# A change to a kernel

A Trainium2 kernel in raw Bass. Each change is traced through the code before it is run; then its result is given, and at the end why.

## The inputs

The reference program's inputs, by name, type and shape:

~~~text
L0_attn_x: float32 [8, 256, 128]
L0_attn_wq_sem: float32 [128, 64]
L0_attn_wk_sem: float32 [128, 64]
L0_attn_wq_geo: float32 [128, 64]
L0_attn_wk_geo: float32 [128, 64]
L0_attn_wv: float32 [128, 128]
L0_attn_wo: float32 [128, 128]
L0_attn_k_sem_null: float32 [64]
L0_attn_k_geo_null: float32 [64]
L0_attn_v_null: float32 [128]
L0_ffn_attn_norm_w: float32 [128]
L0_ffn_ffn_norm_w: float32 [128]
L0_ffn_qkv_w: float32 [128, 1536]
L0_ffn_qkv_b: float32 [1536]
L0_ffn_proj_w: float32 [1024, 128]
L0_ffn_proj_b: float32 [128]
L0_ffn_attn_sink: float32 [16]
L0_ffn_gate_w: float32 [128, 32]
L0_ffn_gate_b: float32 [32]
L0_ffn_W_up: float32 [32, 128, 256]
L0_ffn_W_down: float32 [32, 128, 128]
~~~

## The kernel

This version passes the check below. Parts that the changes do not touch are left out, as marked.

~~~python
import math
from contextlib import ExitStack
import numpy as np
import concourse.bass as bass
from concourse import mybir
ACT = mybir.ActivationFunctionType
ALU = mybir.AluOpType
AX = mybir.AxisListType
F32 = mybir.dt.float32
F32R = mybir.dt.float32r
BF16 = mybir.dt.bfloat16
U32 = mybir.dt.uint32
I32 = mybir.dt.int32
BATCH, T, D = 8, 256, 128
P = 128
TILES = BATCH * T // P
# ... lines 17 to 22 left out
HD = 4
VD = 8
E, TOPK, DFF = 32, 4, 128
# ... lines 26 to 28 left out
ROUNDS = BATCH // 2
UNITS = 2 * 2 * 4
# ... lines 31 to 34 left out
assert TOKENS * TOPK // P + E - 1 <= NBLOCKS
# ... lines 36 to 63 left out
T_ONE = T_IOTA16 + TILES
# ... lines 65 to 70 left out
def shape_constants():
# ... lines 72 to 80 left out
    ffn = rotary(angle, DH ** -0.5, sign) + rotary(angle, 1.0, sign)
# ... lines 82 to 86 left out
    mid = rotary(angle, HD ** -0.5, sign) + rotary(angle, 1.0, sign)
# ... lines 88 to 92 left out
    sixteen = np.tile(np.arange(TILES, dtype=f32) * P, (P, 1))
    table = np.concatenate(ffn + mid + [np.eye(P, dtype=f32), head, iota, blocks, part, region, sixteen,
# ... lines 95 to 98 left out
    before = (query < key).astype(f32)
# ... lines 100 to 106 left out
    def at(self, name, value):
        return self.sems[name], value + self.past[name]
ATTENTION_SIGNALS = dict(
# ... lines 110 to 115 left out
    base_ready=(1, 0), x1_ready=(2, 2), square_ready=(2, 0), rms_step=(4, 0), h2_ready=(2, 0), h2T_ready=(2, 0),
    gate_step=(10, 0), pick_step=(8, 0), pick_ready=(2, 0), picked=(2, 0), place_step=(8, 0),
    top_shift=(2, 0), top_exp=(2, 0), sent0=(32, 0), sent1=(32, 0), sent2=(32, 0), sent3=(32, 0), placed=(2, 0),
    gathered0=(0, 64), gathered1=(0, 64), combined=(0, 8), settled=(0, 1), )
PRIMED = ("exp_done", "pT_ready", "pT1_ready", "yraw_ready", "scores_full", "x1_ready", "place_step", "picked", "placed")
# ... lines 121 to 124 left out
HOLD_US = dict(turn_x=(0.6, 1.0), rope=(1.6, 1.5), value=(0.6, 2.5), null=(0.4, 0.8), weigh=(1.0, 1.0), result=(0.3, 16.5),
               turn_p0=(0.65, 1.5), turn_p1=(0.65, 4.0), turn_r=(0.4, 2.5), project=(2.0, 1.0), turn_h=(0.4, 2.0),
               gate=(0.3, 0.8), place=(0.3, 0.8))
# ... lines 128 to 135 left out
class Frame:
    def __init__(self, now, steps, weigh):
        self.now, self.steps, self.weigh = now, steps, weigh
    def unit(self, lag):
        for k, s in self.now:
            if lag <= s < UNITS + lag:
                return k, s - lag
        return None
class Layer:
    def __init__(self, ffn, signals):
        self.ffn, self.signals = ffn, signals
        self.ropes = QB + KB if ffn else 2
        self.width = DH if ffn else VD
        self.values = KV * DH if ffn else P
        self.lag = lag = 1 if ffn else 2
        self.blocks = ["k0", "q0", "q1", "k1"] + [f"q{n}" for n in range(2, QB)] if ffn else ["k0", "q0"]
        rope = [("rope", i) for i in range(self.ropes)]
        value = [("value", 0), ("value", 1)]
        self.front = [("turn_x", 0)] + (rope[:8] + value[:1] + rope[8:] + value[1:] if ffn else
                                        rope + value + [("null", 0), ("null", 1)])
        at = [4, 5, 5, 6, 6, 6, 7, 8, 9, 9, 10, 10, 10] if ffn else [4, 5, 5, 6, 6, 7, 7]
# ... lines 157 to 163 stand in the diff
                steps[4 * lt + 13].append((0, "gate", lt))
                steps[4 * lt + 16].append((0, "place", lt))
        for ahead in (1, 2):
            for step, slot in zip(self.front, at):
                steps[8 * (ahead - 1) + slot].append((ahead,) + step)
        self.plan = []
        self.now, self.until, self.last = 0.0, [0.0] * SIDE, [None] * SIDE
        self.side = [self.bank_for(kind, self.freed_by(0, 0, kind, arg)) for kind, arg in self.front]
        self.turned, self.result = {}, {}
        n = len(self.front)
        for f in range(UNITS * (ROUNDS - 1) + self.slots):
            now = [(k, f - UNITS * k) for k in range(ROUNDS) if 0 <= f - UNITS * k < self.slots]
            todo = [(k, step) for k, s in now for step in steps[s] if not step[0] or 2 * k + step[0] < BATCH]
            frame = Frame(now, [], None)
            todo.sort(key=lambda what: (what[1][0] == 0, what[1][1] == "place"))
            todo = todo[0:1] + sorted(todo[1:], key=lambda what: (what[1][1] == "place", what[1][0] != 0))
            self.now = max(self.now + SCORES_US, FRAME_US * f)
            for k, step in todo[0:1]:
                n = self.step(frame, k, step, n)
            if frame.unit(lag + 1):
                k, s = frame.unit(lag + 1)
                if ffn:
                    frame.weigh = n
                    self.side.append(self.bank_for("weigh", ("yraw_ready", UNITS * k + s + 1)))
# ... lines 188 to 190 left out
            if frame.unit(lag):
                k, s = frame.unit(lag)
                self.turned[k, s] = [self.bank_for("turn_p0", ("pT_ready", UNITS * k + s + 1))]
                if s // 4 % 2:
                    self.turned[k, s].append(
                        self.bank_for("turn_p1", ("pT1_ready", UNITS // 2 * k + 4 * (s // 8) + s % 4 + 1)))
            for k, step in todo[1:]:
                n = self.step(frame, k, step, n)
            self.plan.append(frame)
        assert n == BATCH * ATTENTION_SIGNALS["misc_full"][0 if ffn else 1]
    def step(self, frame, k, step, n):
        ahead, kind, arg = step
        frame.steps.append((k, step, n))
        self.side.append(self.bank_for(kind, self.freed_by(k, 2 * k + ahead, kind, arg)))
# ... lines 205 to 212 left out
    def freed_by(self, k, b, kind, arg):
# ... lines 214 to 221 left out
        if kind == "turn_r":
# ... lines 223 to 229 left out
        return "place_step", 4 * (4 * k + arg) + 1
def build(nc, x, table, masks, ffn_w, mid_w, columns, rows, w_up, w_down, out):
# ... lines 232 to 237 left out
    with ExitStack() as ctx:
# ... lines 239 to 245 left out
        xr = sb("xr", [P, TILES * D])
# ... lines 247 to 303 left out
        idxf = sb("idxf", [P, TOPK])
        experts_of = sb("experts_of", [P, TILES, TOPK])
        place_of = sb("place_of", [P, TILES, TOPK])
        ntop = sb("ntop", [P, 1])
        etop = sb("etop", [P, TOPK])
        esum = sb("esum", [P, 1])
        wtop = sb("wtop", [P, TILES, TOPK])
        picks = sb("picks", [P, TOPK, E])
# ... lines 312 to 314 left out
        picked = sb("picked", [P, E], BF16)
        earlier = sb("earlier", [P, E], BF16)
        rank = sb("rank", [P, E])
        ranks = sb("ranks", [P, TOPK, E])
        place = sb("place", [P, TOPK])
        row_at = sb("row_at", [P, 4, TOPK], U32)
        first_at = sb("first_at", [P, E])
        matched = sb("matched", [P, 4 * TOPK, E])
        moved = sb("moved", [P, 4 * TOPK])
        answer_at = sb("answer_at", [P, TILES, TOPK], U32)
        answer = sb("answer", [P, 2, 2, TOPK, D])
        nb_more = sb("nb_more", [E, TILES])
# ... lines 327 to 337 left out
        last_answers = shared[:, 0:TILES * TOPK * D].rearrange("p (t k d) -> p t k d", t=TILES, k=TOPK)
# ... lines 339 to 346 left out
        loaded_third = sem("loaded_third")
        cleared = sem("cleared")
        permuted = sem("permuted")
        pads_zero = sem("pads_zero")
        tail_gathered = [sem(f"tail_gathered{n}") for n in range(TILES)]
        tail_step = sem("tail_step")
        blanked = [sem(f"blanked{n}") for n in range(4)]
        prep = sem("prep")
        phase_done = sem("phase_done")
        stored = sem("stored")
        mid_sems = {s: sem(f"mid_{s}") for s, n in ATTENTION_SIGNALS.items() if n[1]}
        ffn_sems = {s: sem(f"ffn_{s}") for s, n in ATTENTION_SIGNALS.items() if n[0]}
        expert_sems = {s: sem(f"expert_{s}") for s in EXPERT_SIGNALS}
        layers = [Layer(True, Signals(ffn_sems, {s: primed(s) for s in ffn_sems})),
                  Layer(False, Signals(mid_sems, {s: primed(s) for s in mid_sems})),
                  Layer(True, Signals(ffn_sems, {s: primed(s) + int(BATCH * ATTENTION_SIGNALS[s][0])
                                                 for s in ffn_sems}))]
# ... lines 364 to 382 stand in the diff
        def take(L, steps, front_step, tail_step):
            for k, (ahead, kind, arg), use in steps:
                misc = side_of(L, use)
                if ahead:
                    front_step(2 * k + ahead, ahead % 2, misc, use, kind, arg)
                else:
                    tail_step(k, misc, use, kind, arg)
        def first_front(L, front_step):
            for n, (kind, arg) in enumerate(L.front):
                front_step(0, 0, side_of(L, n), n, kind, arg)
        def at_slot(frame, slots):
            for k, s in frame.now:
                for n, slot in enumerate(slots):
                    if s == slot:
                        yield k, n
        def ahead_at(frame, slot):
            for k, s in frame.now:
# ... lines 400 to 402 left out
        def fetches_at(frame):
            for k, s in frame.now:
                if k < ROUNDS - 1:
# ... lines 406 to 427 left out
        def _(sp):
# ... lines 429 to 452 left out
            load(stream[:, 4:TILES, :], tokens[:, 4:TILES, :], loaded_third)
# ... lines 454 to 458 left out
            def attention(L):
                if L.ffn:
                    if L is layers[0]:
                        sp.dma_start(routed[E * REGION:XROWS, :].rearrange("(p r) d -> p (r d)", p=P),
                                     nothing[:, 0:D]).then_inc(pads_zero, 16)
                S = L.signals
                def spread_rows(k, lt):
                    tile, par = 4 * k + lt, lt % 2
                    turn = 2 * k + lt // 2
                    sp.wait_ge(*S.at("rT_ready", tile + 1))
                    if later(k) or lt > 1:
                        sp.wait_ge(*S.at(f"r_loaded{par}", (32 if L.ffn else 16) * turn))
                    if L.ffn:
                        sp.dma_start(turned[par], rT[:, par, 0:P]).then_inc(S[f"rT_stored{par}"], 16)
                    else:
                        sp.dma_start(turned_both[par], rT[:, par, :].unsqueeze(1).broadcast_to([H, VD, 2 * P]))\
                            .then_inc(S[f"rT_stored{par}"], 16)
                    sp.wait_ge(*S.at(f"rT_stored{par}", 16 * (turn + 1)))
                    if later(k) or lt > 1:
                        sp.wait_ge(*S.at("yT_ready", tile - 1))
                    if L.ffn:
                        for side in range(2):
                            rows_of = turned[par].rearrange("(g s n) q -> s g (n q)", s=2, n=2)[side]
                            sp.dma_start(spread[DH * side:DH * side + DH, par, :].rearrange("p (g c) -> p g c", g=G),
                                         rows_of.unsqueeze(0).broadcast_to([DH, G, 2 * P]))\
                                .then_inc(S[f"r_loaded{par}"], 16)
                    else:
                        sp.dma_start(spread[:, par, 0:2 * P], turned_both[par].rearrange("h d q -> (h d) q"))\
                            .then_inc(S[f"r_loaded{par}"], 16)
                def load_experts(e, down):
                    W = moe[layers.index(L) // 2]
                    two = slice(e, e + 2)
                    if down:
                        sp.dma_start(by_expert[:, two, 2 * DFF:EW], w_down[two].rearrange("e f d -> f e d"))\
                            .then_inc(W["w_loaded"], 16)
                    else:
                        sp.dma_start(by_expert[:, two, 0:2 * DFF], w_up[two].rearrange("e d f -> d e f"))\
# ... lines 496 to 502 stand in the diff
                body()
            def experts(number):
                S = moe[number]
                L = layers[2 * number]
                for n in range(4):
                    sp.wait_ge(*L.signals.at(f"sent{n}", BATCH * 32))
                sp.wait_ge(pads_zero, 16)
                sp.wait_ge(*S.at("plan_step", 7))
                def store(g):
                    sp.wait_ge(*S.at("y_ready", g + 1))
                    sp.dma_start(answers[P * GROUP * g:P * GROUP * (g + 1), :].rearrange("(b p) d -> p b d", p=P),
                                 ey[:, g % YSLOTS, :, :]).then_inc(S[f"y_stored{g % YSLOTS}"], 16)
                for g in range(NGROUPS):
                    blocks = range(BY_POOL, GROUP)
                    rows = [sp.value_load(block_rows[0:1, GROUP * g + b:GROUP * g + b + 1], min_val=0,
                                          max_val=XROWS - P) for b in blocks]
                    if g >= XSLOTS:
                        sp.wait_ge(*S.at("x_full", g - XSLOTS + 1))
                    for b, at in zip(blocks, rows):
                        sp.dma_start(rows_in[:, g % XSLOTS, b, :], routed[bass.ds(at, P), :])\
                            .then_inc(S[f"x_loaded{g % XSLOTS}"], 16)
                    if g >= XSLOTS:
                        store(g - XSLOTS)
                for g in range(NGROUPS - XSLOTS, NGROUPS):
                    store(g)
            sp.wait_ge(cleared, 1)
            program(sp, attention, experts)
# ... lines 530 to 535 left out
        def _(pe):
            pe.wait_ge(loaded_first, 16 * LOADS[0])
            pe.wait_ge(prep, 16)
            def attention(L):
                S = L.signals
# ... lines 541 to 543 left out
                def front_step(b, par, misc, use, kind, i):
# ... lines 545 to 558 left out
                    elif kind == "value":
                        if not later(b) and L is layers[0]:
# ... lines 561 to 568 left out
                def tail_step(k, misc, use, kind, arg):
# ... lines 570 to 572 left out
                    if kind == "turn_r":
# ... lines 574 to 584 left out
                    elif kind == "turn_h":
                        pe.wait_ge(*S.at("h2_ready", tile + 1))
# ... lines 587 to 590 left out
                    elif kind == "place":
                        pe.wait_ge(*S.at("pick_ready", tile + 1))
                        pe.matmul(misc[:, 0:E], mk[:, B_BEFORE:B_BEFORE + P], picked[:, :], start=True, stop=False)
                        last = pe.matmul(misc[:, 0:E], mk[:, B_ONE:B_ONE + P], earlier[:, :], start=False, stop=True)
                    last.then_inc(S["misc_full"], 1)
                def ffn_scores(k, s, half):
# ... lines 597 to 599 left out
                    if half == 0:
                        if later(k) or s > 1:
                            pe.wait_ge(*S.at("exp_done", UNITS * k + s - 1))
# ... lines 603 to 617 left out
                def mid_scores(k, s, half):
                    b, j, lt, g = 2 * k + s // 8, s // 8, s // 4, s % 4
                    if half == 0:
                        if later(k) or s > 1:
                            pe.wait_ge(*S.at("exp_done", UNITS * k + s - 1))
# ... lines 623 to 646 left out
                def turn_probs(k, s):
                    lt = s // 4
                    pe.wait_ge(*S.at("exp_done", UNITS * k + s + 1))
# ... lines 650 to 656 left out
                def weigh(k, s, use):
                    b, j, lt, g = 2 * k + s // 8, s // 8, s // 4, s % 4
                    pe.wait_ge(*S.at("pT_ready", UNITS * k + s + 1))
# ... lines 660 to 685 left out
                def body():
                    for frame in L.plan:
                        if frame.unit(0):
                            k, s = frame.unit(0)
                            scores(k, s, 0)
                        take(L, frame.steps[0:1], front_step, tail_step)
                        if frame.unit(0):
                            scores(k, s, 1)
                        if frame.unit(L.lag + 1):
                            k, s = frame.unit(L.lag + 1)
                            use = frame.weigh
                            weigh(k, s, use)
                        if frame.unit(L.lag):
                            k, s = frame.unit(L.lag)
                            turn_probs(k, s)
                        take(L, frame.steps[1:], front_step, tail_step)
                body()
# ... lines 703 to 708 stand in the diff
                pe.matmul(ps[0:E, BANK_HT, 0:NBLOCKS], mk[0:E, B_UPTO:B_UPTO + E], nb[:, 0:NBLOCKS],
                          start=True, stop=True)
                pe.matmul(ps[:, BANK_XT, 256:256 + E], nb[:, :], mk[0:E, B_BEFORE:B_BEFORE + E],
                          start=True, stop=True).then_inc(S["end_full"], 1)
                pe.wait_ge(*S.at("end_step", 2))
                pe.matmul(ps[:, BANK_Y, 0:2 * NBLOCKS], ones, chosen[:, :, :].rearrange("e a b -> e (a b)"),
                          start=True, stop=True).then_inc(S["plan_full"], 1)
                pe.wait_ge(*S.at("plan_step", 7))
                pe.wait_ge(*S.at("w_loaded", 16 * E))
                def offset(g, b):
                    c = GROUP * g + b
                    return pe.value_load(block_w[0:1, c:c + 1], min_val=0, max_val=(E - 1) * EW)
                def turn_rows(g):
                    pe.wait_ge(*S.at(f"x_loaded{g % XSLOTS}", 16 * (GROUP - BY_POOL) * (g // XSLOTS + 1)))
                    pe.wait_ge(*S.at(f"x_pooled{g % XSLOTS}", 16 * BY_POOL * (g // XSLOTS + 1)))
                    if g >= 1:
                        pe.wait_ge(*S.at("xT_ready", g))
# ... lines 726 to 728 left out
                def ups(g, at, ahead):
# ... lines 730 to 732 left out
                    for b in range(GROUP):
# ... lines 734 to 736 left out
                        if ahead is not None and b in (1, 3):
                            ahead.append(offset(g + 1, b // 2))
# ... lines 739 to 758 left out
                for g in range(NGROUPS + 1):
# ... lines 760 to 765 left out
                    if more:
                        at[g + 2].append(offset(g + 2, 2))
                    if g < NGROUPS:
                        turn_h(g)
                    if more:
                        at[g + 2].append(offset(g + 2, 3))
                    if g >= 1:
                        downs(g - 1, at[g - 1])
            program(pe, attention, experts)
        @block.vector
        def _(dve):
# ... lines 777 to 781 left out
            dve.memset(earlier[:, :], 0.0).then_inc(prep, 1)
# ... lines 783 to 800 left out
            def attention(L):
                S = L.signals
# ... lines 803 to 806 left out
                def moments(b):
# ... lines 808 to 810 left out
                    dve.tensor_scalar(powers[:, 0, :], mv[:, :, 1], EPS, None, ALU.add).then_inc(S["pow_ready"], 1)
                    if L.ffn:
                        dve.tensor_scalar(powers[:, 1, :], mv[:, :, 1], 1.0 + EPS, EPS * EPS, ALU.mult, ALU.add)\
# ... lines 814 to 829 left out
                def front_step(b, par, misc, use, kind, i):
                    if kind == "rope":
# ... lines 832 to 844 left out
                        for n, to in enumerate((rot_a, rot_b)):
                            src, angle = misc[:, n * T:(n + 1) * T], tb[:, t0 + n * T:t0 + (n + 1) * T]
                            if L.ffn:
# ... lines 848 to 850 left out
                                last = dve.scalar_tensor_tensor(to[:, i % 2, :], src, bias, angle, ALU.add, ALU.mult)
# ... lines 852 to 854 left out
                        if L.ffn and is_key:
# ... lines 856 to 858 left out
                            dve.tensor_tensor(keyT[:, par, kb, :], rot_a[:, i % 2, :], rot_b[:, i % 2, :], ALU.add)\
                                .then_inc(S["k_ready"], 1)
                    elif kind == "value":
# ... lines 862 to 864 left out
                        if L.ffn:
                            dve.tensor_tensor(v[:, par, i, :], misc[:, 0:KV * DH], row[:, R_BV:R_BV + KV * DH],
                                              ALU.add).then_inc(S["v_ready"], 1)
# ... lines 868 to 881 left out
                def row_max(k, s):
                    lt, g = s // 4, s % 4
                    dve.wait_ge(*S.at("scores_full", UNITS * k + s + 1))
                    dve.tensor_reduce(top1[:, s % 2, :], score_view(L, s, lt), AX.X, ALU.max, negate=True)\
                        .then_inc(S["rowmax"], 1)
                    dve.wait_ge(*S.at("rowmax", UNITS * k + s + 1))
                    dve.tensor_tensor(shift[:, lt % 2, 4 * g:4 * g + 4], top1[:, s % 2, :],
                                      negated(lt)[:, 4 * g:4 * g + 4], ALU.min).then_inc(S["shift_ready"], 1)
                def copy_pT(k, s):
                    dve.wait_ge(*S.at("pT_full", UNITS * k + s + 1))
                    dve.tensor_copy(pT[:, s % 2, 0, :], ps[:, BANK_SIDE + L.turned[k, s][0][0], :]).then_inc(S["pT_ready"], 1)
                def sink_shift(k, lt):
                    dve.wait_ge(*S.at("shift_ready", UNITS * k + 4 * lt + 4))
                    dve.tensor_tensor(sshift[:, lt % 2, :], shift[:, lt % 2, :], negated(lt), ALU.subtract)\
                        .then_inc(S["sink_shift"], 1)
                def normaliser(k, lt):
                    tile = 4 * k + lt
                    dve.wait_ge(*S.at("exp_done", UNITS * k + 4 * lt + 4))
                    dve.wait_ge(*S.at("sink_exp", tile + 1))
                    dve.tensor_tensor(by_head(denom[:, lt % 2, :]), by_head(total[:, lt % 2, :]),
                                      rows_by_head(L, sexp[:, lt % 2, :]), ALU.add)\
# ... lines 903 to 907 left out
                def tail_step(k, misc, use, kind, arg):
                    if kind not in ("project", "gate", "place"):
# ... lines 910 to 914 left out
                    if kind == "project" and L.ffn:
                        dve.tensor_tensor(x1[:, :], misc[:, 0:D], base[:, lt // 2, lt % 2, :], ALU.add)\
                            .then_inc(S["x1_ready"], 1)
                        dve.wait_ge(*S.at("x1_ready", tile + 1))
                        dve.scalar_tensor_tensor(xt, x1[:, :], 0.5, xt, ALU.mult, ALU.add)
                    elif kind == "project":
                        dve.tensor_tensor(xt, misc[:, 0:D], xt, ALU.add).then_inc(S["x1_ready"], 1)
                    elif kind == "gate":
                        G0 = 5 * tile
                        dve.wait_ge(*S.at("place_step", 4 * tile))
                        dve.tensor_tensor(gl[:, :], misc[:, 0:E], row[:, R_GB:R_GB + E], ALU.add)\
# ... lines 926 to 933 left out
                        dve.tensor_copy(idxf[:, :], idx[:, 0:TOPK]).then_inc(S["gate_step"], 1)
                        dve.wait_ge(*S.at("gate_step", G0 + 4))
                        shape = [P, TOPK, E]
# ... lines 937 to 939 left out
                    elif kind == "place":
                        G0 = 4 * tile
                        shape = [P, TOPK, E]
                        dve.wait_ge(*S.at("pick_step", 4 * tile + 4))
                        dve.tensor_tensor(rank[:, :], misc[:, 0:E], tb[:, T_BASE:T_BASE + E], ALU.add)\
                            .then_inc(S["place_step"], 1)
                        dve.wait_ge(*S.at("place_step", G0 + 1))
                        dve.tensor_tensor(ranks[:, :, :], picks[:, :, :], rank[:, :].unsqueeze(1).broadcast_to(shape),
                                          ALU.mult).then_inc(S["place_step"], 1)
                        dve.wait_ge(*S.at("place_step", G0 + 2))
                        dve.wait_ge(*S.at("placed", tile))
                        dve.tensor_reduce(place[:, :], ranks[:, :, :], AX.X, ALU.add).then_inc(S["place_step"], 1)
                        dve.wait_ge(*S.at("place_step", G0 + 3))
                        if later(k):
                            dve.wait_ge(*S.at(f"sent{lt}", 64 * k))
                        dve.tensor_copy(row_at[:, lt, :], place[:, :]).then_inc(S["place_step"], 1)
                def combine(b, par):
                    dve.wait_ge(*S.at(f"gathered{par}", 64 * (b - par) + 128))
                    for n in range(TOPK):
                        for t in range(2):
# ... lines 960 to 963 left out
                            dve.scalar_tensor_tensor(xt, answer[:, par, t, n, :], w, xt, ALU.mult, ALU.add)\
# ... lines 965 to 974 left out
                first_front(L, front_step)
                if L is layers[0]:
                    dve.wait_ge(loaded_third, 16 * LOADS[2])
                    dve.wait_ge(loaded_second, 16 * LOADS[1])
                def body():
                    for frame in L.plan:
                        take(L, frame.steps[0:1], front_step, tail_step)
                        if frame.unit(0):
                            k, s = frame.unit(0)
                            row_max(k, s)
                        for kk, lt in at_slot(frame, (4, 8, 12, 16)):
                            sink_shift(kk, lt)
                        for b, par in ahead_at(frame, 1 if L.ffn else 2):
                            moments(b)
                        if frame.unit(L.lag):
                            k, s = frame.unit(L.lag)
                            copy_pT(k, s)
# ... lines 992 to 998 stand in the diff
                                combine(b, par)
                            statistics(b)
                            dve.wait_ge(*S.at("stats", 2 * b + 2))
                body()
            def experts(number):
                S = moe[number]
                count = ps[0:E, BANK_XT, 0:NBLOCKS]
                end = ps[0:E, BANK_HT, 0:NBLOCKS]
                plan = ps[:, BANK_Y, 0:2 * NBLOCKS].rearrange("p (a b) -> p a b", a=2)
                block = tb[:, T_CID:T_CID + NBLOCKS]
                dve.wait_ge(*S.at("count_full", 1))
                dve.memset(earlier[:, :], 0.0)
                dve.tensor_tensor(nb_more[:, :], count[:, 0:TILES], tb[0:E, T_IOTA16:T_IOTA16 + TILES], ALU.is_gt)\
                    .then_inc(S["nb_step"], 1)
                dve.wait_ge(*S.at("nb_step", 1))
                dve.tensor_reduce(nb_one[:, :], nb_more[:, :], AX.X, ALU.add).then_inc(S["nb_step"], 1)
                dve.wait_ge(*S.at("nb_step", 2))
# ... lines 1016 to 1026 left out
                dve.scalar_tensor_tensor(block_row[:, :], block, 0.0, plan[:, 1, :], ALU.add, ALU.subtract)\
# ... lines 1028 to 1034 left out
                dve.scalar_tensor_tensor(region_row[:, :], plan[:, 0, :], float(REGION), block_row[:, :],
                                         ALU.mult, ALU.add).then_inc(S["plan_step"], 1)
# ... lines 1037 to 1039 left out
                dve.tensor_scalar(rows_at[:, :], region_row[:, :], float(E * REGION), tb[:, T_PART:T_PART + 1],
                                  ALU.min, ALU.add).then_inc(S["plan_step"], 1)
# ... lines 1042 to 1055 left out
                def find_answers(q, step):
                    tiles = slice(4 * q, 4 * q + 4)
                    shape = [P, 4 * TOPK, E]
                    if step == 0:
                        if q:
                            dve.wait_ge(*S.at("at_step", 3 * q))
                        mine = experts_of[:, tiles, :].rearrange("p t k -> p (t k)")
                        dve.tensor_tensor(matched[:, :, :], iota.unsqueeze(1).broadcast_to(shape),
                                          mine.unsqueeze(2).broadcast_to(shape), ALU.is_equal)\
                            .then_inc(S["at_step"], 1)
                    elif step == 1:
                        dve.wait_ge(*S.at("at_step", 3 * q + 1))
                        dve.tensor_tensor(matched[:, :, :], matched[:, :, :],
                                          first_at[:, :].unsqueeze(1).broadcast_to(shape), ALU.mult)\
                            .then_inc(S["at_step"], 1)
                    elif step == 2:
                        dve.wait_ge(*S.at("at_step", 3 * q + 2))
                        if q:
                            dve.wait_ge(*S.at("at_ready", q))
# ... lines 1075 to 1080 stand in the diff
                for g in range(NGROUPS):
                    gated(g)
                    if 4 <= g < 20:
                        find_answers((g - 4) // 4, (g - 4) % 4)
                    copy_h(g)
                if number:
                    for b in range(BATCH):
                        for t in range(2):
                            dve.wait_ge(tail_gathered[2 * b + t], 16 * TOPK)
                        for n in range(TOPK):
                            for t in range(2):
                                tile = 2 * b + t
                                if n:
                                    dve.wait_ge(tail_step, 8 * b + 2 * n + t - 1)
                                xt = xr[:, tile * P:(tile + 1) * P]
                                last = dve.scalar_tensor_tensor(xt, last_answers[:, tile, n, :], wtop[:, tile, n:n + 1],
                                                                xt, ALU.mult, ALU.add)
                                last.then_inc(tail_step, 1)
            program(dve, attention, experts)
        @block.scalar
        def _(act):
# ... lines 1102 to 1111 left out
            def attention(L):
                S = L.signals
# ... lines 1114 to 1121 left out
                def exps(k, s):
                    lt, g = s // 4, s % 4
                    act.wait_ge(*S.at("shift_ready", UNITS * k + s + 1))
# ... lines 1125 to 1133 left out
                def copy_pT1(k, s):
                    act.wait_ge(*S.at("pT_full", UNITS * k + s + 1))
# ... lines 1136 to 1150 left out
                def tail_step(k, misc, use, kind, arg):
                    lt = arg
                    tile = 4 * k + lt
                    if kind == "turn_r":
# ... lines 1155 to 1167 left out
                    elif kind == "gate":
                        act.wait_ge(*S.at("top_shift", tile + 1))
                        act.activation(etop[:, :], top8[:, 0:TOPK], ACT.Exp, bias=ntop[:, :], accum_out=esum[:, :])\
                            .then_inc(S["top_exp"], 1)
                first_front(L, front_step)
                def blank_next(k, lt):
                    if k:
                        act.wait_ge(blanked[lt], 16 * k)
                    to = routed[0:E * REGION, :].rearrange("(e t r) d -> t e (r d)", e=E, t=TILES)
                    to = to[4 * k + lt:4 * k + lt + 1].rearrange("o e (c n) -> (o e) c n", n=BLANK)
                    act.dma_start(to, nothing[0:E, :].unsqueeze(1).broadcast_to([E, STRIPE // BLANK, BLANK]))\
                        .then_inc(blanked[lt], 16)
                def body():
                    for frame in L.plan:
                        if L is layers[0]:
                            for k, lt in at_slot(frame, (2, 6, 10, 14)):
                                blank_next(k, lt)
                        take(L, frame.steps[0:1], front_step, tail_step)
# ... lines 1186 to 1196 left out
                        for kk, lt in at_slot(frame, (4, 8, 12, 16)):
                            sink_exp(kk, lt)
# ... lines 1199 to 1201 left out
                        take(L, frame.steps[1:], front_step, tail_step)
                body()
            def experts(number):
                S = moe[number]
                def copy_x(g):
                    act.wait_ge(*S.at("x_full", g + 1))
                    if g >= 2:
                        act.wait_ge(*S.at("up_full", g - 1))
                    act.activation(eT[:, g % 2, :, :], ps[:, BANK_XT, :].rearrange("p (b d) -> p b d", b=GROUP),
                                   ACT.Copy, scale=col[:, C_W2:C_W2 + 1]).then_inc(S["xT_ready"], 1)
                def silu(g):
                    act.wait_ge(*S.at("up_full", g + 1))
                    if g >= 2:
                        act.wait_ge(*S.at("h_ready", g - 1))
                    up = ps[:, BANK_UP + 2 * (g % 2):BANK_UP + 2 * (g % 2) + 2, :]\
                        .rearrange("p a (b f) -> p (a b) f", b=2)
                    act.activation(sg[:, g % 2, :, :], up[:, :, DFF:2 * DFF], ACT.Silu).then_inc(S["sg_ready"], 1)
                def copy_y(g):
                    act.wait_ge(*S.at("y_full", g + 1))
                    if g >= YSLOTS:
                        act.wait_ge(*S.at(f"y_stored{g % YSLOTS}", 16 * (g // YSLOTS)))
                    act.activation(ey[:, g % YSLOTS, :, :], ps[:, BANK_Y + g % 2, :].rearrange("p (b d) -> p b d", b=GROUP),
                                   ACT.Copy, scale=0.5).then_inc(S["y_ready"], 1)
                copy_x(0)
                copy_x(1)
                silu(0)
                for g in range(NGROUPS + 1):
                    if g + 2 < NGROUPS:
                        copy_x(g + 2)
                    if g + 1 < NGROUPS:
                        silu(g + 1)
                    if g >= 1:
                        copy_y(g - 1)
            program(act, attention, experts)
        @block.gpsimd
        def _(pool):
# ... lines 1238 to 1240 left out
            def attention(L):
                S = L.signals
                def front_step(b, par, misc, use, kind, i):
                    if kind == "rope" and L.ffn and L.blocks[i][0] == "q":
# ... lines 1245 to 1247 left out
                        pool.tensor_tensor(qT[:, par, block_of(L, i), :], rot_a[:, i % 2, :], rot_b[:, i % 2, :], ALU.add)\
                            .then_inc(S["q_ready"], 1)
                    if kind == "rope" and not L.ffn:
# ... lines 1251 to 1253 left out
                        if i == 0:
                            pool.tensor_tensor(kT[:, :], rot_a[:, 0, :], rot_b[:, 0, :], ALU.add)\
                                .then_inc(S["kT_ready"], 1)
                        else:
                            pool.tensor_tensor(qT[:, par, 0, :], rot_a[:, 1, :], rot_b[:, 1, :], ALU.add)\
                                .then_inc(S["q_ready"], 1)
                def residual_base(b, par):
# ... lines 1261 to 1263 left out
                    for t in range(2):
                        last = pool.tensor_tensor(base[:, par, t, :], xn[:, t, :], row[:, R_PB:R_PB + D], ALU.add)
# ... lines 1266 to 1283 left out
                def rms_norm(k, lt):
                    tile = 4 * k + lt
                    pool.wait_ge(*S.at("square_ready", tile + 1))
                    pool.tensor_tensor(msq_eps[:, :], msq[:, :], eps[:, :], ALU.add).then_inc(S["rms_step"], 1)
# ... lines 1288 to 1292 left out
                        pool.wait_ge(*S.at(f"sent{lt}", 64 * k))
                    pool.tensor_tensor(row_out[:, lt, :], x1[:, :], rms[:, 0:1].broadcast_to([P, D]), ALU.mult)\
                        .then_inc(S["h2_ready"], 1)
                def pick(k, lt):
                    tile = 4 * k + lt
                    step = 4 * tile
                    pool.wait_ge(*S.at("top_exp", tile + 1))
                    pool.tensor_tensor(rsum[:, :], esum[:, :], minus_one[:, :], ALU.pow)\
                        .then_inc(S["pick_step"], 1)
                    pool.wait_ge(*S.at("gate_step", 5 * tile + 5))
                    pool.tensor_tensor(pairs[:, :, :], picks[:, 0:2, :], picks[:, 2:4, :], ALU.add)\
                        .then_inc(S["pick_step"], 1)
                    pool.wait_ge(*S.at("pick_step", step + 2))
                    if later(k) or lt > 0:
                        pool.wait_ge(*S.at("picked", tile))
                    pool.tensor_tensor(picked[:, :], pairs[:, 0, :], pairs[:, 1, :], ALU.add)\
                        .then_inc(S["pick_ready"], 1)
                    pool.tensor_copy(experts_of[:, tile:tile + 1, :].rearrange("p t k -> p (t k)"), idxf[:, :])\
# ... lines 1311 to 1328 stand in the diff
                def normalise(k, lt):
                    tile, par = 4 * k + lt, lt % 2
                    turn = 2 * k + lt // 2
                    n = H * DH if L.ffn else P
                    y, r = yraw[:, par, 0:n], spread[:, par, 0:n]
                    pool.wait_ge(*S.at(f"r_loaded{par}", (32 if L.ffn else 16) * (turn + 1)))
                    pool.wait_ge(*S.at("yraw_ready", UNITS * k + 4 * lt + 4 if L.ffn else tile + 1))
                    pool.wait_ge(*S.at("x1_ready", tile))
                    if not L.ffn:
                        pool.tensor_tensor(nully[:, :], spread[:, par, P:2 * P], null_v[:, 0:1].broadcast_to([P, P]), ALU.mult)\
                            .then_inc(S["null_step"], 1)
                        pool.wait_ge(*S.at("null_step", 2 * tile + 1))
                        pool.tensor_tensor(y, y, nully[:, :], ALU.add).then_inc(S["null_step"], 1)
                        pool.wait_ge(*S.at("null_step", 2 * tile + 2))
                    pool.tensor_tensor(yT[:, 0:n], y, r, ALU.mult).then_inc(S["yT_ready"], 1)
                def fetch(c, par, part):
                    for j in part:
                        t, n = j // TOPK, j % TOPK
# ... lines 1347 to 1356 left out
                first_front(L, front_step)
                if not L.ffn:
                    for g in range(G):
                        spread_keys(0, 0, g)
                        fetch(1, 1, range(2 * g, 2 * g + 2))
                def body():
                    for frame in L.plan:
                        for kk, lt in at_slot(frame, [4 * lt + 9 for lt in range(4)]):
                            normalise(kk, lt)
                        for b, par in ahead_at(frame, 2):
                            root(b)
                        if L.ffn:
                            for b, par in ahead_at(frame, 6):
                                residual_base(b, par)
                        take(L, frame.steps, front_step, tail_step)
                        if L.ffn:
                            for kk, lt in at_slot(frame, (11, 15, 19, 23)):
# ... lines 1374 to 1382 stand in the diff
                                    spread_keys(b, par, g)
                            for c, par, j in fetches_at(frame):
                                if j == 0:
                                    pool.wait_ge(*S.at("combined", 8 * (c - 1)))
                                fetch(c, par, (j,))
                if L is layers[0]:
                    pool.wait_ge(loaded_second, 16 * LOADS[1])
                body()
            def experts(number):
                S = moe[number]
                L = layers[2 * number]
                for n in range(4):
                    pool.wait_ge(*L.signals.at(f"sent{n}", BATCH * 32))
                pool.wait_ge(pads_zero, 16)
                pool.wait_ge(*S.at("plan_step", 7))
                for g in range(NGROUPS):
                    for b in range(BY_POOL):
                        c = GROUP * g + b
                        if g >= XSLOTS and b == 0:
                            pool.wait_ge(*S.at("x_full", g - XSLOTS + 1))
                        pool.indirect_dma_start(
                            rows_in[:, g % XSLOTS, b, :], None, routed,
                            bass.IndirectOffsetOnAxis(rows_at[:, c:c + 1], 0)).then_inc(S[f"x_pooled{g % XSLOTS}"], 16)
                if number:
                    for n in range(YSLOTS):
                        pool.wait_ge(*S.at(f"y_stored{n}", 16 * (NGROUPS // YSLOTS)))
                    pool.wait_ge(*S.at("at_ready", 4))
                    pool.wait_ge(*S.at("y_full", NGROUPS))
                    for tile in range(TILES):
                        for n in range(TOPK):
                            pool.indirect_dma_start(
                                last_answers[:, tile, n, :], None, answers,
                                bass.IndirectOffsetOnAxis(answer_at[:, tile, n:n + 1], 0))\
                                .then_inc(tail_gathered[tile], 16)
            program(pool, attention, experts)
# ... lines 1418 to 1452 left out
~~~

## The check

Each version is built for the chip and then run in the instruction-level simulator with its race detector on. The run must end, and the outputs must be finite and agree with the reference within bounds. A version can fail by a data race, a semaphore race, a deadlock, NaN or inf, wrong values, a read of memory that it has not written, or a refusal by the build. The simulator fills memory that was never written with NaN and refuses most reads of bytes that still belong to an earlier tile.

## Change 1, to the kernel above

~~~diff
--- before.py
+++ after.py
@@ -157,7 +157,7 @@
         self.slots = UNITS + (17 if ffn else 7)
         steps = [[] for _ in range(self.slots)]
         for lt in range(4):
-            steps[4 * lt + 6].append((0, "turn_r", lt))
+            steps[4 * lt + (5 if ffn and lt == 3 else 6)].append((0, "turn_r", lt))
             steps[4 * lt + 10].append((0, "project", lt))
             if ffn:
                 steps[4 * lt + 12].append((0, "turn_h", lt))
@@ -364,19 +364,16 @@
         moe = [Signals(expert_sems, {s: 0 for s in expert_sems}), Signals(expert_sems, EXPERT_SIGNALS)]
         LOADS = 15, 11, 5
         ENGINES = 5
-        PHASES = ("ffn0", "experts0", "mid", "ffn1", "experts1")
         def phase(eng, n):
             eng.drain().then_inc(phase_done, 1)
             eng.wait_ge(phase_done, ENGINES * (n + 1))
         def program(eng, attention, experts):
             attention(layers[0])
+            experts(0)
             phase(eng, 0)
-            experts(0)
+            attention(layers[1])
             phase(eng, 1)
-            attention(layers[1])
-            phase(eng, 2)
             attention(layers[2])
-            phase(eng, 3)
             experts(1)
         def side_of(L, use):
             return ps[:, BANK_SIDE + L.side[use][0], :]
@@ -496,7 +493,7 @@
                             .then_inc(W["w_loaded"], 16)
                 def body():
                     for f, frame in enumerate(L.plan):
-                        for kk, lt in at_slot(frame, [4 * lt + 6 for lt in range(4)]):
+                        for kk, lt in at_slot(frame, [4 * lt + 5 + (lt < 3 or not L.ffn) for lt in range(4)]):
                             spread_rows(kk, lt)
                         if L.ffn and 8 <= f < 8 + E:
                             load_experts((f - 8) // 2 * 2, f % 2)
@@ -703,6 +700,7 @@
             def experts(number):
                 S = moe[number]
                 ones = tb[0:E, T_ONE:T_ONE + P]
+                pe.wait_ge(*layers[2 * number].signals.at("picked", TILES))
                 pe.matmul(ps[0:E, BANK_XT, 0:NBLOCKS], earlier[:, :], mk[:, B_ONE:B_ONE + NBLOCKS],
                           start=True, stop=True).then_inc(S["count_full"], 1)
                 pe.wait_ge(*S.at("nb_step", 3))
@@ -992,7 +990,7 @@
                         take(L, frame.steps[1:], front_step, tail_step)
                         for b, par in ahead_at(frame, 2):
                             norm(b)
-                        for kk, lt in at_slot(frame, (5, 9, 13, 17)):
+                        for kk, lt in at_slot(frame, (5, 9, 13, 16 if L.ffn else 17)):
                             normaliser(kk, lt)
                         for b, par in ahead_at(frame, 0 if L.ffn else 1):
                             if not L.ffn:
@@ -1075,6 +1073,7 @@
                         dve.tensor_reduce(moved[:, :], matched[:, :, :], AX.X, ALU.add).then_inc(S["at_step"], 1)
                     else:
                         dve.wait_ge(*S.at("at_step", 3 * q + 3))
+                        dve.wait_ge(*layers[2 * number].signals.at("placed", TILES))
                         dve.tensor_tensor(answer_at[:, tiles, :].rearrange("p t k -> p (t k)"),
                                           place_of[:, tiles, :].rearrange("p t k -> p (t k)"), moved[:, :], ALU.add)\
                             .then_inc(S["at_ready"], 1)
@@ -1311,18 +1310,18 @@
                         .then_inc(S["pick_step"], 1)
                     pool.tensor_tensor(wtop[:, tile:tile + 1, :].rearrange("p t k -> p (t k)"), etop[:, :],
                                        rsum[:, 0:1].broadcast_to([P, TOPK]), ALU.mult).then_inc(S["pick_step"], 1)
+                def account(k, lt):
+                    tile = 4 * k + lt
+                    pool.wait_ge(*S.at("place_step", 4 * tile + 4))
+                    pool.wait_ge(*S.at("pick_ready", tile + 1))
+                    pool.wait_ge(*S.at("pick_step", 4 * tile + 4))
+                    pool.wait_ge(*S.at("h2_ready", tile + 1))
+                    if L is layers[0]:
+                        pool.wait_ge(blanked[lt], 16 * (k + 1))
+                    pool.tensor_tensor(earlier[:, :], earlier[:, :], picked[:, :], ALU.add).then_inc(S["picked"], 1)
+                    pool.tensor_copy(place_of[:, tile:tile + 1, :].rearrange("p t k -> p (t k)"), place[:, :])\
+                        .then_inc(S["placed"], 1)
                 def send(k, lt, n):
-                    tile = 4 * k + lt
-                    if n == 0:
-                        pool.wait_ge(*S.at("place_step", 4 * tile + 4))
-                        pool.wait_ge(*S.at("pick_ready", tile + 1))
-                        pool.wait_ge(*S.at("pick_step", 4 * tile + 4))
-                        pool.wait_ge(*S.at("h2_ready", tile + 1))
-                        if L is layers[0]:
-                            pool.wait_ge(blanked[lt], 16 * (k + 1))
-                        pool.tensor_tensor(earlier[:, :], earlier[:, :], picked[:, :], ALU.add).then_inc(S["picked"], 1)
-                        pool.tensor_copy(place_of[:, tile:tile + 1, :].rearrange("p t k -> p (t k)"), place[:, :])\
-                            .then_inc(S["placed"], 1)
                     pool.indirect_dma_start(
                         routed, bass.IndirectOffsetOnAxis(row_at[:, lt, n:n + 1], 0),
                         row_out[:, lt, :], None).then_inc(S[f"sent{lt}"], 16)
@@ -1374,9 +1373,16 @@
                                 rms_norm(kk, lt)
                             for kk, lt in at_slot(frame, (14, 18, 22, 26)):
                                 pick(kk, lt)
+                            for kk, lt in at_slot(frame, [4 * lt + 17 for lt in range(4)]):
+                                account(kk, lt)
                             for n in range(TOPK):
                                 for kk, lt in at_slot(frame, [4 * lt + 17 + n for lt in range(4)]):
-                                    send(kk, lt, n)
+                                    if kk < ROUNDS - 1 or lt != 2:
+                                        send(kk, lt, n)
+                            for kk, lt in at_slot(frame, [UNITS + 13]):
+                                if kk == ROUNDS - 1:
+                                    for n in range(TOPK):
+                                        send(kk, 2, n)
                         if not L.ffn:
                             for g in range(G):
                                 for b, par in ahead_at(frame, 5 + g):
~~~

### Trace

1. Hunks in order.
   - `turn_r` for `lt == 3` of an ffn layer moves from slot 18 to 17, changing the plan and side-bank choices.
   - `PHASES` goes. `program` keeps two `phase` calls: after `experts(0)` and after `attention(layers[1])`.
   - `spread_rows` follows to slot 17.
   - PE `experts` gains a wait on `picked`.
   - `normaliser` for ffn `lt == 3` moves from slot 17 to 16.
   - DVE `find_answers` gains a wait on `placed`.
   - `account` is split out of `send`.
   - Last-round sends of `lt == 2` move to slot `UNITS + 13`.

2. Do the phase counts still meet? `phase(eng, 0)` waits `phase_done >= 5` and `phase(eng, 1)` waits 10. Each of five engines increments once per call. An engine reaches its second increment only after seeing 5, so no increment of phase 1 can stand in for one of phase 0. No printed line reads `PHASES` after the change.

3. What did the two removed barriers order? They stood between `attention(layers[0])` and `experts(0)`, and between `attention(layers[2])` and `experts(1)`. The first expert instruction is the PE matmul reading `earlier`. Its wait is `picked` at 16. The signal table gives `picked=(2, 0)`, 2 per batch and 16 per ffn layer. `account` increments once per tile, for 4 rounds of 4. Layer 2 adds its past through `primed(s) + BATCH * 2`. The wait therefore means the add into `earlier` of the last `account` has finished, not that of an earlier one.

4. Could PE hit a PSUM bank still read by another engine? The skill's PSUM page says that two engines on one bank and quadrant collide, reads included. The experts write `BANK_UP`, `BANK_XT`, `BANK_HT` and `BANK_Y`. The last `account` waits for `place_step` 4 * 15 + 4 = 64, so DVE has read the last `misc`. It also waits for `pick_step` 64, which follows `top_exp` of ACT's last gate. Scores, turned probabilities, `turn_r`, `project` and `turn_h` of tile 15 lie upstream of its gate. No attention reader of PSUM is left behind.

5. Is `earlier` safe against the DVE memset? `dve.wait_ge(*S.at("count_full", 1))` precedes `dve.memset(earlier[:, :], 0.0)`, and `count_full` rides on the second reader's chain: the count matmul itself. The earlier `place` matmuls complete before it, since matmuls complete in program order. The pool add finished before `picked` reached 16. That closes both directions.

6. Which other pool products do the experts read? `experts_of` and `wtop` are written in `pick` with `pick_step` increments, and `account` waits `4 * tile + 4` before adding to `earlier`. So both are ordered by `picked` through PE to DVE. `place_of` is different: its copy comes after the `picked` increment, so `picked` alone says nothing about its completion. The added `placed` wait at 16 sits directly before the `place_of` read in step 3 of `find_answers`. `placed=(2, 0)` gives the same 16. Pool does this copy before it enters `experts`, so the wait cannot block for ever.

7. Do the row DMAs remain ordered? SP and Pool both wait `sent{n}` at `BATCH * 32` = 256, which is 4 rounds of 4 DMAs of 16. They also wait for `pads_zero` and `plan_step` 7 before touching `routed` or `rows_in`. The skill's DMA page says that only the full increment means the data has landed; these waits ask for the full total. `blanked` is waited in `account`, ahead of every send of that tile.

8. Does the send rearrangement lose or double a send? For `kk` 0 to 2 nothing is skipped. For `kk` 3, tiles 0, 1 and 3 go at 17–20, 21–24 and 29–32. Tile 2 used slots 25–28 and now issues four at 16 + 13 = 29. The ffn layer has 33 slots, so 29 and 32 exist. `account(3, 2)` still runs at slot 25, earlier in pool order. `row_at[:, 2, :]` and `row_out[:, 2, :]` are rewritten only in the next layer's round, behind `sent2`. The round-3 reuse waited `64 * 3` before these four sends. Closed.

9. Does moving `account` ahead of the n loop alter its order? It used to run first at n = 0. Slots 17, 21, 25 and 29 of round k meet slots 1, 5, 9 and 13 of round k+1, so one account occurs per frame. `pick` of the next tile, at 14 + 4 lt, waits `picked` from slot 13 + 4 lt. For the next round, `pick` at slot 30 follows account at 29, and `place` at 32 follows too. No cycle appears.

10. Does `normaliser` at slot 16 wait for something later on DVE? It needs `exp_done` for unit 15 and `sink_exp` of tile 4k+3. ACT issues that `sink_exp` at slot 16, and its input `sink_shift` is issued by DVE in the same frame before `normaliser`. DVE also issues `row_max` of the next round's unit 0, `copy_pT` and both step groups before it. Behind it come only `combine` and `statistics` of a later batch, whose `moments` run a frame later. ACT lines 1186 to 1196 are left out; no printed wait there points at frame-16 statistics.

11. Does `turn_r` at 17 follow its inputs and keep its order? Slot 17 holds `gate` of `lt` 1 and front values. Stable sorting puts the front step first, then `gate` 1, then `turn_r` 3. PE, DVE, ACT and Pool use this same list. ACT's gate waits on DVE's gate, whose PE input depends on `turn_h` at 16, so `turn_r` 3 is not needed. `misc_full` counts still follow the shared use index.

12. Are the par-1 buffers free one frame earlier? `spread_rows` at `[6, 10, 14, 17]` waits `rT_ready` tile+1, `r_loaded1` for the previous turn, and `yT_ready` at `tile - 1`. For `lt` 3 that is normalise of `lt` 1, at pool slot 13. Pool's normalise for `lt` 3 stays at 21. The wait closes the early load. The `rT` rewrite wait lies in unprinted ACT lines, as do the `bank_for` details; both are signal-driven by index, not by frame.

13. Does the tail hold without barriers? `last_answers` lies in `shared`; Pool waits all `y_stored`, `at_ready` 4 and `y_full` NGROUPS first, and everything of attention precedes `picked`. DVE's `xt` updates are followed by DVE increments in `place_step`, far upstream of `tail_gathered`.

14. Weighing: no fault was found. The riskiest new access is the unbarriered read of `place_of`, closed by the `placed` wait at `TILES`; next is the count matmul on `earlier`, closed by `picked`. Remaining doubt is the recomputed bank plan, where a deadlock would be the likeliest failure. The forecast is a pass.

Verdict before the run: it passes the check (chance of passing: 82 in 100).

### Result

The version passed the check. It also gave the right result on a Trainium2 chip.

## Why change 1 passed

A near version failed with a data race:

~~~text
RaceCondition: Single-core race (core 0)
READ(place_of) without proper synchronization with prior op WRITE(place_of) which is Pool instruction #325, but this READ is only synchronized with Pool instructions through #324.
Prior Instruction I-20907 :  PL TensorCopy out=[dt.float32@place_of_set+60:[[64, 128], [1, 4]]] in=[dt.float32@place_set:[[4, 128], [1, 4]]]  update:S[ffn_placed]++1
Current Instruction I-14869 : DVE TensorTensor wait:S[expert_at_step]>=12 out=[dt.uint32@answer_at_set+48:[[64, 128], [1, 16]]] in=[dt.float32@place_of_set+48:[[64, 128], [1, 16]], dt.float32@moved_set:[[16, 128], [1, 16]]] op=AluOpType.add  update:S[expert_at_ready]++1
~~~

From that version to this one:

~~~diff
--- before.py
+++ after.py
@@ -1074,4 +1074,5 @@
                     else:
                         dve.wait_ge(*S.at("at_step", 3 * q + 3))
+                        dve.wait_ge(*layers[2 * number].signals.at("placed", TILES))
                         dve.tensor_tensor(answer_at[:, tiles, :].rearrange("p t k -> p (t k)"),
                                           place_of[:, tiles, :].rearrange("p t k -> p (t k)"), moved[:, :], ALU.add)\
~~~

The riskiest point is the read of `place_of` by DVE in `find_answers`. The kernel before the change had a drain and an all-engine barrier, `phase(eng, 0)` and `phase(eng, 3)`, between an ffn attention and its experts; both boundaries lose it. `picked` now reaches DVE through PE: PE waits for `TILES`, does the count matmul, and DVE waits for `count_full`. But in `account` the add that increments `picked` is issued before the `tensor_copy` into `place_of`, which increments `placed`. `picked` therefore cannot vouch for the copy.

The message shows this gap: the read is "only synchronized with Pool instructions through #324", and the write is #325, updating `ffn_placed`. The read at `place_of_set+48` spans 16 floats and so contains the four that the copy writes at +60, tile 15. The one differing line, the wait on `"placed"` at `TILES`, stands just before that read and is met only after the sixteenth copy.

The deciding rule comes from the code and the message: a semaphore orders what its incrementing instruction completes, not the instruction after it. `earlier` needs no more, since its own add increments `picked`; `experts_of` and `wtop` need no more, since `account` waits for `pick_step` before that add. The result reports a correct run on a chip too; no chip run of the near version is shown.

The trace in hindsight. The forecast was right. Step 6 decided it: it saw that `picked` "alone says nothing about its completion" and closed the read with `placed`, the pair in the near version's message. Step 11 says slot 17 holds "front values"; from the lists, with 13 entries and `at` value 9 twice, it is `rope` 7 and `value` 0, one value. Step 12's "signal-driven by index, not by frame" is a guess about left-out lines; the printed `self.now = max(self.now + SCORES_US, FRAME_US * f)` brings the frame into the planner's state. Step 12 also puts `bank_for` among the ACT lines, but it is called as a method of `Layer`. Step 10 also leans on left-out ACT lines, and it counts `combine` behind the ffn `normaliser`, although `combine` stands under `if not L.ffn:` and never runs in an ffn layer. Step 13's "everything of attention precedes `picked`" is false: the last `place_of` copy and the last sends are issued after the last `picked` add, as step 6 itself says of the copy. The pass settles the doubt about a deadlock from the recomputed bank plan for this build.

To carry over. When a barrier between two phases is replaced by semaphore waits, list every buffer the later phase reads or overwrites and find the increment on the last instruction that used it, or, if that is a compute instruction, on a later compute instruction of the same engine; one from an earlier instruction of the same engine does not cover it.
